# A change to a kernel

A Trainium2 kernel in Tile for eight cores. Each change is traced through the code before it is run; then its result is given, and at the end why.

## The inputs

From the reference program:

~~~python
kernel_name = 'mk_adj_ffn_d1_adj_r2_23b90b'
~~~

The reference program's inputs, by name, type and shape, before any split over the cores:

~~~text
x: bfloat16 [3327, 128]
adj: bfloat16 [3327, 3327]
L0_gnn_gat_W: bfloat16 [3, 128, 128]
L0_gnn_gat_a: bfloat16 [3, 256, 1]
L0_gnn_edge_Wih: bfloat16 [384, 128]
L0_gnn_edge_Whh: bfloat16 [384, 128]
L0_gnn_edge_bih: bfloat16 [384]
L0_gnn_edge_bhh: bfloat16 [384]
L0_gnn_node_Wih: bfloat16 [384, 128]
L0_gnn_node_Whh: bfloat16 [384, 128]
L0_gnn_node_bih: bfloat16 [384]
L0_gnn_node_bhh: bfloat16 [384]
L0_ffn_Wr: bfloat16 [128, 8]
L0_ffn_br: bfloat16 [8]
L0_ffn_ln_g: bfloat16 [8, 128]
L0_ffn_ln_b: bfloat16 [8, 128]
L0_ffn_W1: bfloat16 [8, 128, 512]
L0_ffn_b1: bfloat16 [8, 512]
L0_ffn_W2: bfloat16 [8, 512, 128]
L0_ffn_b2: bfloat16 [8, 128]
~~~

## The kernel

This version passes the check below. Parts that the changes do not touch are left out, as marked.

~~~python
import ml_dtypes
import numpy as np
import concourse.bass as bass
from concourse import mybir
N = 3327
D = 128
NC = 8
L = 416
Q = 104
KT = 26
NE = 8
H = 512
NH = 3
EPS = 1e-5
LO = 71.0
TOP = 70.0
RNG = LO + TOP
HB = 70.0
CUT = RNG - 16.0
HTOP = 80.0
F32 = mybir.dt.float32
BF = mybir.dt.bfloat16
U32 = mybir.dt.uint32
I32 = mybir.dt.int32
AF = mybir.ActivationFunctionType
OP = mybir.AluOpType
AX = mybir.AxisListType
PARTS = ((0, 2), (2, 4))
def input_shard_spec():
    return {}
def _consts():
    c = np.zeros((128, 628), np.float32)
# ... lines 33 to 52 left out
    c[:, 602:628] = np.arange(KT)[None, :]
    return c.astype(ml_dtypes.bfloat16)
def _general(tc, ins, out, cdram):
    nc = tc.nc
    x, adj = ins["x"], ins["adj"]
    V, S, T_ = nc.vector, nc.scalar, nc.tensor
    B, W, LT = Q, N + 1, N - 128 * (KT - 1)
    table = nc.dram_tensor("scores_tab", [6, W], F32)
    with tc.sbuf_pool(name="g_sb", bufs=1) as gp, tc.psum_pool(name="g_ps", bufs=1) as pp:
        def ft(shape, name, dt=F32):
            return gp.tile(shape, dt, name="g_" + name)
        def pt():
            return pp.tile([128, 512], F32, name="g_pt", tag="pt", bufs=2)
        def ptb():
            return pp.tile([128, 1024], BF, name="g_ptb", tag="ptb", bufs=1)
        def pa(i):
            return pp.tile([128, 512], F32, name="g_pa%d" % i, tag="pa%d" % i, bufs=1)
# ... lines 70 to 78 left out
        def turn(dst, src, np_, nf):
            p = pt()
            T_.transpose(p[0:nf, 0:np_], src, idf[0:np_, 0:np_])
            V.tensor_copy(dst, p[0:nf, 0:np_])
        def norm(dst, src, np_, nm):
            st = ft([np_, 6], "st" + nm)
            m = ft([np_, 2], "m" + nm)
            V.bn_stats(st[:], src)
            V.bn_aggr(m[:], st[:])
            S.activation(m[:, 1:2], m[:, 1:2], AF.Sqrt, bias=epsc[0:np_, :])
            V.reciprocal(m[:, 1:2], m[:, 1:2])
            V.tensor_scalar(dst, src, m[:, 0:1], m[:, 1:2], OP.subtract, OP.mult)
        xb = ft([128, KT, D], "xb", BF)
        V.memset(xb[:, KT - 1, :], 0.0)
# ... lines 93 to 118 left out
        G = ft([128, KT, 12], "G")
# ... lines 120 to 139 left out
        at, c = {}, 0
# ... lines 141 to 158 left out
        b2 = ft([1, NE, D], "b2", BF)
        nc.sync.dma_start(out=b2[:], in_=ins["L0_ffn_b2"][:, :].unsqueeze(0))
        wrb = ft([D, NE], "wrb", BF)
        wr = ft([D, NE], "wr")
# ... lines 163 to 168 left out
        A = ft([B, W], "A", BF)
# ... lines 170 to 172 left out
        def load(r0):
            nc.sync.dma_start(out=A[:, 0:N], in_=adj[bass.ds(r0, B), :])
            V.tensor_tensor(dt_[:], A[:, bass.ds(r0, B)], eye, OP.mult)
            V.tensor_reduce(de[:], dt_[:], AX.X, OP.add)
            V.tensor_tensor(A[:, bass.ds(r0, B)], A[:, bass.ds(r0, B)], off, OP.mult)
        def tile_T(t):
            p = ptb()
            T_.transpose(p[:, 0:B], A[:, t * 128:(t + 1) * 128], idb[0:B, 0:B])
            return p
        Pm = ft([128, 2, B], "Pm")
        s6 = ft([6, B], "s6")
# ... lines 184 to 204 left out
        sq = {k: ft([D, B], k) for k in ("hl", "wT", "ns", "es", "r", "z", "n", "hn", "sum", "xT")}
        rw = {k: ft([B, D], k) for k in ("x1", "xt", "xn", "acc")}
        lg, m8, i8 = ft([B, NE], "lg"), ft([B, 8], "m8"), ft([B, 8], "i8", U32)
        i2, ww, gts, gt2 = ft([B, 2], "i2"), ft([B, 2], "ww"), ft([B, NE], "gts"), ft([B, NE], "gt2")
        xe, ge = ft([D, B], "xe", BF), ft([128, 4, B], "ge", BF)
        ob = ft([B, D], "ob", BF)
        def cell(kind, j, src, dst):
# ... lines 212 to 223 left out
            S.activation(sq["n"][:], sq["hn"][:], AF.Tanh, bias=bias[:, 4 * j + 2:4 * j + 3])
            V.tensor_tensor(dst, sq["hl"][:], sq["n"][:], OP.subtract)
            V.tensor_tensor(dst, dst, sq["z"][:], OP.mult)
            V.tensor_tensor(dst, dst, sq["n"][:], OP.add)
        def rows(r0):
# ... lines 229 to 233 left out
            V.tensor_scalar(none[:], A[:], 0.0, -9e15, OP.is_equal, OP.mult)
            pn, pe = pa(0), pa(1)
            for t in range(KT):
                p = tile_T(t)
                V.tensor_copy(sq["wT"][:], p[:, 0:B])
                T_.matmul(pn[:, 0:B], h[:, t, :], sq["wT"][:], start=(t == 0), stop=(t == KT - 1))
            V.tensor_copy(sq["ns"][:], pn[:, 0:B])
            for i in range(NH):
                nc.sync.dma_start(out=ep[:, 0:N], in_=table[i, 0:N].partition_broadcast(B))
# ... lines 243 to 267 left out
            T_.matmul(p[0:B, 0:NE], sq["xT"][:], wr[:], start=True, stop=True)
            V.tensor_tensor(lg[:], p[0:B, 0:NE], br[:], OP.add)
            V.max(m8[:], lg[:])
            V.max_index(i8[:], m8[:], lg[:])
            V.tensor_copy(i2[:], i8[:, 0:2])
            V.tensor_tensor(dif[:], m8[:, 0:1], m8[:, 1:2], OP.subtract)
            S.activation(dif[:], dif[:], AF.Tanh, scale=0.5)
            V.tensor_scalar(ww[:, 0:1], dif[:], 0.5, 0.5, OP.mult, OP.add)
            V.tensor_scalar(ww[:, 1:2], dif[:], -0.5, 0.5, OP.mult, OP.add)
            V.tensor_scalar(gts[:], iot[:], i2[:, 0:1], ww[:, 0:1], OP.is_equal, OP.mult)
            V.tensor_scalar(gt2[:], iot[:], i2[:, 1:2], ww[:, 1:2], OP.is_equal, OP.mult)
            V.tensor_tensor(gts[:], gts[:], gt2[:], OP.add)
            turn(sq["xT"][:], rw["xn"][:], B, 128)
            V.tensor_copy(rw["acc"][:], rw["x1"][:])
            lg_, lb_, b1_ = at["L0_ffn_ln_g"], at["L0_ffn_ln_b"], at["L0_ffn_b1"]
            for e in range(NE):
# ... lines 284 to 288 left out
                for c in range(4):
                    k = b1_ + 4 * e + c
                    S.activation(ge[:, c, :], p[:, c * B:(c + 1) * B], AF.Gelu, bias=cols[:, k:k + 1])
                p = pt()
                for c in range(4):
                    T_.matmul(p[0:B, 0:D], ge[:, c, :], W2[:, e, c, :], start=(c == 0), stop=False)
                T_.matmul(p[0:B, 0:D], one[:], b2[:, e, :], start=False, stop=True)
                V.scalar_tensor_tensor(rw["acc"][:], p[0:B, 0:D], gts[:, e:e + 1], rw["acc"][:], OP.mult, OP.add)
            V.tensor_copy(ob[:], rw["acc"][:])
            nc.sync.dma_start(out=out[bass.ds(r0, B), :], in_=ob[:])
        for body in (scores, rows):
# ... lines 300 to 302 left out
def kernel(tc, ins, outs):
# ... lines 304 to 306 left out
    V, S, G, T_ = nc.vector, nc.scalar, nc.gpsimd, nc.tensor
# ... lines 308 to 310 left out
    with tc.sbuf_pool(name="const", bufs=1) as cp, \
         tc.sbuf_pool(name="big", bufs=1) as bp, \
         tc.sbuf_pool(name="work", bufs=2) as wp, \
         tc.psum_pool(name="ps", bufs=1) as pp:
        tp_tags, tp_n = ['tp', 'py'], [0]
        def tpt():
            tp_n[0] += 1
            return pp.tile([128, 1024], BF, tag=tp_tags[tp_n[0] % len(tp_tags)], bufs=1, name="tp")
        def mm():
            return pp.tile([128, 512], F32, tag="mm", bufs=2, name="mm")
        def bigt():
            return pp.tile([128, 2048], BF, tag="big", bufs=2, name="bigt")
        def big():
            return pp.tile([128, 2, 512], F32, tag="big", bufs=2, name="big")
        NM = max(T1 - T0 for T0, T1 in PARTS) * Q
        ct = cp.tile([128, 628], BF, name="ct")
        epsc = cp.tile([128, 3], F32, name="epsc")
        scr = cp.tile([128, 1], F32, name="scr")
        iof = cp.tile([128, 128], BF, name="iof")
        ist = bp.tile([128, 128, KT], BF, name="ist", tag="W2")
        G.iota(iof[:], pattern=[[1, 128]], base=1, channel_multiplier=0, allow_small_or_imprecise_dtypes=True)
        xs = bp.tile([128, KT, D], BF, name="xs", tag="xs")
        A = bp.tile([Q, 4, N + 1], BF, name="A", tag="A")
# ... lines 334 to 339 left out
        sa = cp.tile([6, D], BF, name="sa")
        gw = cp.tile([D, NH, D], BF, name="gw")
# ... lines 342 to 349 left out
        sm = cp.tile([28, D], BF, name="sm")
        xl = cp.tile([Q, 4, D], BF, name="xl")
# ... lines 352 to 362 left out
        nc.sync.dma_start(out=xl[96:Q - 1].rearrange("q t d -> q (t d)"),
                          in_=x[bass.ds(r0 + 384, 28), :].rearrange("(q t) d -> q (t d)", t=4))
        nc.sync.dma_start(out=xl[Q - 1:Q, 0:3, :], in_=x[bass.ds(r0 + 412, 3), :].unsqueeze(0))
        nc.sync.dma_start(out=xl[Q - 1:Q, 3, :], in_=x[bass.ds(rl, 1), :])
        gru_n = {}
        for k in ("edge_Wih", "edge_Whh", "node_Wih", "node_Whh"):
            gru_n[k] = cp.tile([D, 3, D], BF, name="n_" + k)
# ... lines 370 to 375 left out
        dg = cp.tile([1, Q, 4], BF, name="dg")
# ... lines 377 to 379 left out
        nc.sync.dma_start(out=dg[:, Q - 1, 0:3], in_=adj[:, :].rearrange("a b -> (a b)")
                          [bass.ds(rd + (L - 4) * (N + 1), 3, N + 1)].unsqueeze(0))
        nc.sync.dma_start(out=dg[:, Q - 1, 3:4], in_=adj[bass.ds(rl, 1), bass.ds(rl, 1)])
        W1 = bp.tile([D, NE, H], BF, name="W1")
        nc.sync.dma_start(out=W1[:], in_=ins["L0_ffn_W1"][:, :, :].rearrange("e d h -> d e h"))
        b2 = cp.tile([NE, D], BF, name="b2")
        nc.sync.dma_start(out=b2[:], in_=ins["L0_ffn_b2"][:, :])
        wr = cp.tile([D, NE], BF, name="wr")
        nc.sync.dma_start(out=wr[:], in_=ins["L0_ffn_Wr"][:, :])
        br = cp.tile([Q, NE], BF, name="br")
        nc.sync.dma_start(out=br[:], in_=ins["L0_ffn_br"][:].partition_broadcast(Q))
        idb = ct[:, 0:128]
        idf = cp.tile([128, 128], F32, name="idf")
        selu = cp.tile([128, NH], F32, name="selu")
        iot = cp.tile([Q, NE], F32, name="iot")
        onesb = cp.tile([128, 128], BF, name="onesb")
        G.memset(onesb[:], 1.0)
        Gs = cp.tile([128, KT, 32], BF, name="Gs")
        G.memset(Gs[:], 0.0)
        wS = cp.tile([128, KT, 32], BF, name="wS")
        G.memset(wS[:], 0.0)
        mhalf = cp.tile([Q, 4, 2], F32, name="mhalf")
        G.memset(mhalf[:], -0.5)
        onr = cp.tile([1, 128], BF, name="onr")
        G.memset(onr[:], 1.0)
        def stats(src, st, ts):
            for t in ts:
                V.bn_stats(st[:, t, :], src(t))
        def mean_var(st, parts, n, mu, vv, nm):
            dm = cp.tile([parts, n], F32, name=nm + "dm")
            V.tensor_tensor(mu, st[:, :, 1], st[:, :, 4], OP.add)
            V.tensor_tensor(dm[:], st[:, :, 1], st[:, :, 4], OP.subtract)
            V.tensor_tensor(vv, st[:, :, 2], st[:, :, 5], OP.add)
            V.tensor_scalar(mu, mu, 0.5, None, OP.mult)
            V.scalar_tensor_tensor(dm[:], dm[:], 0.25, dm[:], OP.mult, OP.mult)
            V.scalar_tensor_tensor(vv, vv, 1.0 / D, dm[:], OP.mult, OP.add)
        def split3(dst, src, shape, nm):
            r1 = cp.tile(shape, F32, name=nm + "r1")
            V.tensor_copy(dst(0), src)
            V.tensor_tensor(r1[:], src, dst(0), OP.subtract)
            V.tensor_copy(dst(1), r1[:])
            V.tensor_tensor(dst(2), r1[:], dst(1), OP.subtract)
        AT = bp.tile([128, KT, L], BF, name="AT")
        P = bp.tile([128, KT, L], BF, name="P", tag="P")
        xT = bp.tile([D, KT, 128], BF, name="xT", tag="xT")
        mu = cp.tile([128, KT], F32, name="mu")
        rs = cp.tile([128, KT], F32, name="rs")
        ast = cp.tile([128, KT, 6], F32, name="ast")
        def undiag(T):
            dsl = A[:, T, bass.ds(pid_v * L + T, Q, 4)]
            V.tensor_tensor(dsl, dsl, ct[0:Q, 369:473], OP.mult)
        def transA(T, copy8):
            Ar = A[:, T, :].rearrange("q (p t) -> q t p", t=KT)
            p = bigt()
            for i in range(18):
                o = (i // 9) * 1024 + (i % 9) * Q
                T_.transpose(p[:, o:o + Q], Ar[:, i, :], idb[0:Q, 0:Q])
            S.copy(AT[:, 0:18, T * Q:(T + 1) * Q].rearrange("p (b t) q -> p b t q", b=2),
                   p[:].rearrange("p (b n) -> p b n", b=2)[:, :, 0:9 * Q].rearrange("p b (t q) -> p b t q", q=Q))
            p = tpt()
            for i in range(8):
                T_.transpose(p[:, i * Q:(i + 1) * Q], Ar[:, 18 + i, :], idb[0:Q, 0:Q])
            copy8(AT[:, 18:26, T * Q:(T + 1) * Q], p[:, 0:8 * Q].rearrange("p (t q) -> p t q", q=Q))
        def mask(T):
            c = slice(T * Q, (T + 1) * Q)
            V.tensor_scalar(P[:, 18:26, c], AT[:, 18:26, c], 0.0, None, OP.is_gt)
            V.tensor_scalar(P[:, 0:18, c], AT[:, 0:18, c], 0.0, None, OP.is_gt)
        E_ = mybir.EngineType
        mr = tc.manual_schedule(engines={E_.PE, E_.DVE, E_.Activation})
        mr.__enter__()
        hs = bp.tile([128, D + 5, KT], BF, name="hs", tag="hs")
        S.copy(ist[:], iof[:].unsqueeze(2).broadcast_to([128, 128, KT]))
        S.copy(idf[:], ct[:, 0:128])
        src = lambda t: xs[:, t, :]
# ... lines 454 to 465 left out
        saT = cp.tile([128, 6], BF, name="saT")
        gwT = cp.tile([D, NH, D], BF, name="gwT")
# ... lines 468 to 473 left out
        wa = cp.tile([D, NH], F32, name="wa")
        wr1 = cp.tile([D, NH], F32, name="wr1")
        waS = cp.tile([D, 9], BF, name="waS")
        cs = cp.tile([128, NH], F32, name="cs")
# ... lines 478 to 483 left out
        stats(src, ast, range(20, 21))
        V.tensor_tensor(wr1[:], wa[:], waS[:, 0:3], OP.subtract)
        undiag(2)
        V.tensor_copy(waS[:, 3:6], wr1[:])
        stats(src, ast, range(21, 22))
        V.tensor_tensor(waS[:, 6:9], wr1[:], waS[:, 3:6], OP.subtract)
        stats(src, ast, range(22, KT))
        mean_var(ast, 128, KT, mu[:], rs[:], "a")
# ... lines 492 to 499 left out
        gt = cp.tile([128, KT, NH], F32, name="gt")
        gm = cp.tile([128, KT, NH], F32, name="gm")
        gr1 = cp.tile([128, KT, NH], F32, name="gr1")
        V.tensor_reduce(cs[:], p9[:, 0:9].rearrange("p (k h) -> p h k", h=NH), AX.X, OP.add)
        V.tensor_reduce(gt[:], pg[:, 0:9 * KT].rearrange("p (t k h) -> p t h k", k=3, h=NH), AX.X, OP.add)
        V.tensor_tensor(gm[:], mu[:].unsqueeze(2).broadcast_to([128, KT, NH]),
                        cs[:].unsqueeze(1).broadcast_to([128, KT, NH]), OP.mult)
        undiag(3)
        V.tensor_tensor(gt[:], gt[:], gm[:], OP.subtract)
        mask(1)
        V.reciprocal(rs[:], rs[:])
        V.tensor_tensor(gt[:], gt[:], rs[:].unsqueeze(2).broadcast_to([128, KT, NH]), OP.mult)
        V.tensor_copy(Gs[:, :, 0:3], gt[:])
        transA(2, V.tensor_copy)
        V.tensor_tensor(gr1[:], gt[:], Gs[:, :, 0:3], OP.subtract)
        V.tensor_copy(Gs[:, :, 3:6], gr1[:])
        V.tensor_tensor(Gs[:, :, 6:9], gr1[:], Gs[:, :, 3:6], OP.subtract)
        mask(2)
        transA(3, V.tensor_copy)
        S.copy(selu[:], ct[:, 128:131])
        mask(3)
        ps = mm()
        pu = mm()
        us = wp.tile([128, L], F32, name="us", bufs=1)
        el = cp.tile([NH, Q, 4], F32, name="el")
        def score(T0, T1):
            for t in range(KT):
                g = t % 4
                T_.matmul(ps[32 * g:32 * g + 32, T0 * Q:T1 * Q], Gs[:, t, :], P[:, t, T0 * Q:T1 * Q],
                          start=(t < 4), stop=(t >= KT - 4), tile_position=(0, 32 * g), skip_group_check=True)
        def gather(T0, T1):
            c0, c1 = T0 * Q, T1 * Q
            S.copy(us[:, c0:c1], ps[:, c0:c1])
            T_.matmul(pu[0:NH, c0:c1], selu[:], us[:, c0:c1], start=True, stop=True)
            S.copy(el[:, :, T0:T1].rearrange("h q t -> h t q"), pu[0:NH, c0:c1].rearrange("h (t q) -> h t q", q=Q))
        sp = tpt()
        T_.transpose(sp[:, 0:28], sm[:, :], idb[0:28, 0:28])
        smT = cp.tile([128, 28], F32, name="smT")
        Ce = cp.tile([D, NE, D], BF, name="Ce")
        def make_Ce(e):
            S.activation(Ce[:, e, 0:D - 1], ct[:, 137:264], AF.Copy, scale=smT[:, e:e + 1])
            S.copy(Ce[:, e, D - 1:D], smT[:, 8 + e:9 + e])
# ... lines 542 to 550 left out
        atd = nc.dram_tensor("adj_cols", [128 * KT, L], BF)
        nc.scalar.dma_start(out=atd[:, :].rearrange("(p t) n -> p t n", t=KT), in_=AT[:])
        S.copy(hs[:, D + 3, :], ct[:, 601:602].broadcast_to([128, KT]))
        S.copy(hs[:, D + 4, :], ct[:, 602:628])
        bias = cp.tile([D, 8], F32, name="bias")
# ... lines 556 to 560 left out
        whA = bp.tile([128, 4, D, KT], BF, name="whA", tag="A")
        ngs = cp.tile([128, 9], F32, name="ngs")
# ... lines 563 to 565 left out
        def negatives_s(i0, i1):
            for i in range(i0, i1):
                S.activation(junk_s, AT[:, 2 * i:2 * i + 2, :], AF.Relu, scale=-1.0, accum_out=ngs[:, i:i + 1])
        def negatives_v(i):
            V.tensor_scalar(junk_v, AT[:, 10 + 4 * i:14 + 4 * i, :], 0.0, 0.0, OP.min, OP.add,
                            accum_out=ngs[:, 5 + i:6 + i])
        negatives_s(0, 2)
        ev = cp.tile([128, NH, KT], F32, name="ev")
# ... lines 574 to 578 left out
        xc = bp.tile([128, D, KT], BF, name="xc", tag="xc")
        rsb = cp.tile([128, KT], BF, name="rsb")
        def centre(d0, d1):
            G.tensor_tensor(xc[:, d0:d1, :], xs[:, :, d0:d1].rearrange("p t d -> p d t"),
                            mu[:].unsqueeze(1).broadcast_to([128, d1 - d0, KT]), OP.subtract)
            V.tensor_tensor(hs[:, d0:d1, :], xc[:, d0:d1, :], rsb[:].unsqueeze(1).broadcast_to([128, d1 - d0, KT]), OP.mult)
        V.tensor_copy(rsb[:], rs[:])
        centre(0, 64)
        centre(64, 128)
        gruT = {}
        def gru_w(k):
            p = tpt()
            for g in range(3):
                T_.transpose(p[:, g * D:(g + 1) * D], gru_n[k][:, g, :], idb)
            gruT[k] = cp.tile([D, 3, D], BF, name="t_" + k)
            S.copy(gruT[k][:].rearrange("p a b -> p (a b)"), p[:, 0:3 * D])
        W1p = bp.tile([D, NE, H], BF, name="W1p")
        def w1_mm(e0):
            p = big()
            for i in range(2):
                T_.matmul(p[:, i, :], Ce[:, e0 + i, :], W1[:, e0 + i, :], start=True, stop=True)
            return p
        def w1_cp(e0, p):
            S.copy(W1p[:, e0:e0 + 2, :], p[:])
            add_b1(e0, e0 + 2)
        def add_b1(e0, e1):
            G.dma_start(out=W1p[127:128, e0:e1, :], in_=ins["L0_ffn_b1"][e0:e1, :].unsqueeze(0), accum_op=OP.add)
        wp0 = w1_mm(0)
        ks = ("edge_Wih", "edge_Whh", "node_Wih", "node_Whh")
        nsb = cp.tile([D, L], BF, name="nsb")
        def neighbour_sums(T0, T1, ps, ts):
            c = slice(T0 * Q, T1 * Q)
            n = (T1 - T0) * Q
            for t in ts:
                T_.matmul(ps[:, 0:n], hs[:, 0:D, t], AT[:, t, c], start=(t == 0), stop=(t == KT - 1))
                if t == KT - 1:
                    S.copy(nsb[:, c], ps[:, 0:n])
        pns = pp.tile([128, 512], F32, tag="tp", bufs=1, name="pns")
        neighbour_sums(0, 4, pns, range(0, 6))
        mx = cp.tile([128, NH], F32, name="mx")
        mg = cp.tile([NH, 1], F32, name="mg")
        ex = cp.tile([128, 2, NH, KT], F32, name="ex")
        wE = cp.tile([128, 6, KT], BF, name="wE")
        wR = cp.tile([128, NH, KT], BF, name="wR")
        mk = cp.tile([128, KT], F32, name="mk")
        cu = cp.tile([128, KT], F32, name="cu")
        cb_ = cp.tile([128, 1], BF, name="cb")
        po = cp.tile([128, KT], BF, name="po")
        wh0 = bp.tile([128, D, KT], BF, name="wh0", tag="xT")
        Sel = whA[:, 2]
        whs = [wh0[:], whA[:, 0], whA[:, 1]]
        mul = cp.tile([Q, 4], F32, name="mul")
        rsl = cp.tile([Q, 4], F32, name="rsl")
        vl = cp.tile([Q, 4], F32, name="vl")
        lst = cp.tile([Q, 4, 6], F32, name="lst")
# ... lines 634 to 643 left out
        p = mm()
        T_.matmul(p[:, 0:NH], mg[:].broadcast_to([NH, 128]), idf[0:NH, 0:NH], start=True, stop=True)
        neighbour_sums(0, 4, pns, range(9, 22))
        V.tensor_tensor(ex[:, 0], ev[:], p[:, 0:NH].unsqueeze(2).broadcast_to([128, NH, KT]), OP.subtract)
        V.tensor_scalar(ex[:, 1], ex[:, 0], LO, TOP, OP.subtract, OP.min)
        S.activation(wE[:, 0:3, :], ex[:, 1], AF.Exp)
        S.activation(wE[:, 3:6, :], ex[:, 0], AF.Exp, bias=epsc[:, 2:3])
        V.tensor_tensor(wR[:], wE[:, 0:3, :], rs[:].unsqueeze(1).broadcast_to([128, 3, KT]), OP.mult)
        S.copy(wS[:, :, 0:6].rearrange("p t w -> p w t"), wE[:])
        S.activation(scr[:], epsc[:, 1:2], AF.Gelu)
        def make_wh(h):
            V.tensor_tensor(whs[h], xc[:], wR[:, h:h + 1, :].broadcast_to([128, D, KT]), OP.mult)
        make_wh(0)
        V.tensor_reduce(mk[:], ex[:, 0].rearrange("p h t -> p t h"), AX.X, OP.max)
# ... lines 658 to 660 left out
        hl = cp.tile([Q, 4, D], F32, name="hl")
        for T in range(4):
            V.tensor_scalar(hl[:, T, :], xl[:, T, :], mul[:, T:T + 1], rsl[:, T:T + 1], OP.subtract, OP.mult)
        ps = mm()
        for t in range(KT):
# ... lines 666 to 668 left out
        dsb = cp.tile([128, L], BF, name="dsb")
# ... lines 670 to 677 left out
        def dens():
            p = mm()
            for w in range(2):
                for T in range(4):
                    T_.matmul(p[0:12, 128 * w:128 * w + Q], ct[:, 273 + 12 * (4 * w + T):285 + 12 * (4 * w + T)],
                              dsb[:, T * Q:(T + 1) * Q], start=(T == 0), stop=(T == 3))
            return p
        def high(pn, h, c0, n):
            T_.matmul(pn[:, 1, 0:n], whi[:, h, :], ATs[:, c0:c0 + n], start=True, stop=True)
        def numer(h, c0, n, mids={}, hi=True):
            pn = big()
            for t in range(KT):
                for f in mids.get(t, ()):
                    f()
                T_.matmul(pn[:, 0, 0:n], whs[h][:, :, t], AT[:, t, c0:c0 + n], start=(t == 0), stop=(t == KT - 1))
            if hi:
                high(pn, h, c0, n)
            return pn
        rB = cp.tile([D, NH, 2, L], BF, name="rB")
        def spread(h):
            for w in range(2):
                pr = mm()
                for T in range(4):
                    k = 4 * h + T
                    T_.matmul(pr[:, T * Q:(T + 1) * Q], idb[0:12, k:k + 1].broadcast_to([12, 128]), rb[:, w, :],
                              start=True, stop=True)
                S.copy(rB[:, h, w, :], pr[:, 0:L])
        def scaled(h, pn, T0, T1):
            n = (T1 - T0) * Q
            nr = wp.tile([D, 2, n], BF, name="nr%d" % h, tag="nr%d" % h, bufs=1)
            V.tensor_tensor(nr[:], pn[:, :, 0:n], rB[:, h, :, T0 * Q:T1 * Q], OP.mult)
            return nr
        def support(nrs, n, pe, copy):
            for h in range(NH):
                for w in range(2):
                    T_.matmul(pe[:, 0:n], gw[:, h, :], nrs[h][:, w, :],
                              start=(h + w == 0), stop=(h == NH - 1 and w == 1))
            es = wp.tile([D, n], BF, name="es", tag="es")
            copy(es[:], pe[:, 0:n])
            return es
        T0, T1 = PARTS[0]
        n0 = (T1 - T0) * Q
        nrs = []
        box = {}
        def mid0():
            box["d"] = dens()
        poff = pp.tile([128, 512], F32, tag="py", bufs=1, name="poff")
        def position():
            T_.matmul(poff[:, 0:1], ct[:, 473:601], cb_[:], start=True, stop=True)
        pn0 = numer(0, T0 * Q, n0, {4: [position], 13: [mid0]}, hi=False)
        V.scalar_tensor_tensor(po[:], cu[:], poff[:, 0:1], mk[:], OP.add, OP.mult)
        V.tensor_tensor(Sel, ist[:], po[:].unsqueeze(1).broadcast_to([128, 128, KT]), OP.is_equal)
        make_wh(1)
        p = box["d"]
        dd = cp.tile([12, 2, Q], F32, name="dd")
        sel = cp.tile([12, Q], F32, name="selm")
        ds = cp.tile([12, Q], F32, name="dsel")
        rb = cp.tile([12, 2, Q], BF, name="rb")
# ... lines 736 to 745 left out
        ATs = cp.tile([128, L], BF, name="ATs")
        whi = cp.tile([128, NH, D], BF, name="whi")
        ph_ = pp.tile([128, 512], F32, tag="py", bufs=1, name="ph_")
        for t in range(KT):
            T_.matmul(ph_[:, 0:D + 5], Sel[:, :, t], hs[:, :, t], start=(t == 0), stop=(t == KT - 1))
        hi = cp.tile([128, D + 5], F32, name="hi")
        S.copy(hi[:], ph_[:, 0:D + 5])
        sloti = cp.tile([128, 1], U32, name="sloti")
# ... lines 754 to 762 left out
        negatives_v(2)
        nrs.append(scaled(0, pn0, T0, T1))
        negatives_v(0)
        nrs.append(scaled(1, pn1, T0, T1))
        negatives_v(1)
        negatives_v(3)
        mr.__exit__(None, None, None)
        W2 = bp.tile([D, NE, 4 * D], BF, name="W2", tag="W2")
# ... lines 771 to 773 left out
        dB = cp.tile([D, L], F32, name="dB")
# ... lines 775 to 778 left out
        hT = cp.tile([D, L], F32, name="hT")
        hTb = cp.tile([D, L], BF, name="hTb")
# ... lines 781 to 785 left out
        xlT = cp.tile([D, L], BF, name="xlT")
        S.copy(xlT[:], p[:, 0:L])
        dH = cp.tile([D, L], F32, name="dH")
        S.mul(dH[:], dB[:], 0.5)
        dh = cp.tile([D, L], F32, name="dh")
        V.tensor_tensor(dh[:], dH[:], hT[:], OP.mult)
        xd = cp.tile([D, L], F32, name="xd")
        V.tensor_tensor(xd[:], xlT[:], dh[:], OP.add)
        def hn_half(kind, b):
            p = mm()
            T_.matmul(p[:, 0:L], gruT[kind + "_Whh"][:, 2, :], hTb[:], start=True, stop=True)
            hn = cp.tile([D, L], F32, name=kind + "hn")
            S.activation(hn[:], p[:, 0:L], AF.Identity, bias=bias[:, b + 3:b + 4], scale=0.5)
            return hn
        def gru(kind, b, hn, src, c0, cn, bank):
            cl = slice(c0, c0 + cn)
            tg = []
            for g in range(2):
                p = bank()
                T_.matmul(p[:, 0:cn], gruT[kind + "_Whh"][:, g, :], hTb[:, cl], start=True, stop=False)
                T_.matmul(p[:, 0:cn], gruT[kind + "_Wih"][:, g, :], src, start=False, stop=True)
                t = wp.tile([D, NM], F32, name="mgate%d" % g, bufs=2)
                S.activation(t[:, 0:cn], p[:, 0:cn], AF.Tanh, bias=bias[:, b + g:b + g + 1], scale=0.5)
                tg.append(t)
            p = bank()
            T_.matmul(p[:, 0:cn], gruT[kind + "_Wih"][:, 2, :], src, start=True, stop=True)
            rn = wp.tile([D, NM], F32, name="mrn", bufs=2)
            V.scalar_tensor_tensor(rn[:, 0:cn], tg[0][:, 0:cn], 1.0, hn[:, cl], OP.add, OP.mult)
            V.tensor_tensor(rn[:, 0:cn], p[:, 0:cn], rn[:, 0:cn], OP.add)
            n = wp.tile([D, NM], F32, name="mnn", bufs=2)
            S.activation(n[:, 0:cn], rn[:, 0:cn], AF.Tanh, bias=bias[:, b + 2:b + 3])
            q = wp.tile([D, NM], F32, name="zd", bufs=2)
            V.tensor_tensor(q[:, 0:cn], hT[:, cl], n[:, 0:cn], OP.subtract)
            V.scalar_tensor_tensor(q[:, 0:cn], tg[1][:, 0:cn], 1.0, q[:, 0:cn], OP.add, OP.mult)
            return n[:, 0:cn], q[:, 0:cn]
        hn_e = hn_half("edge", 0)
        hn_n = hn_half("node", 4)
        X0 = cp.tile([D, L], F32, name="X0")
        def edge(T0, T1, bank):
            cl = slice(T0 * Q, T1 * Q)
            n, q = gru("edge", 0, hn_e, nsb[:, cl], T0 * Q, (T1 - T0) * Q, bank)
            V.scalar_tensor_tensor(X0[:, cl], q, 0.5, n, OP.mult, OP.add)
            V.tensor_tensor(X0[:, cl], X0[:, cl], dB[:, cl], OP.mult)
            V.tensor_tensor(X0[:, cl], X0[:, cl], xd[:, cl], OP.add)
        ab = [0]
        def bank():
            ab[0] += 1
            return pp.tile([128, 512], F32, tag=("tp", "py")[ab[0] % 2], bufs=1, name="bank")
        pn2 = numer(2, T0 * Q, n0)
        nrs.append(scaled(2, pn2, *PARTS[0]))
        es0 = support(nrs, n0, bank(), V.tensor_copy)
        edge(T0, T1, mm)
        wrf = cp.tile([D, NE], F32, name="wrf")
        V.tensor_copy(wrf[:], wr[:])
        p = mm()
        T_.matmul(p[:, 0:NE], onesb[:, :], wr[:], start=True, stop=True)
        csr = cp.tile([128, NE], F32, name="csr")
        V.tensor_copy(csr[:], p[:, 0:NE])
        def run(g):
            try:
                while True:
                    next(g)
            except StopIteration as end:
                return end.value
        def middle_a(pt, es, bank):
            T0, T1 = PARTS[pt]
            nT, c0, n_ = T1 - T0, T0 * Q, (T1 - T0) * Q
            cl = slice(c0, c0 + n_)
            tg = []
            for g in (0, 1):
                p = bank()
                T_.matmul(p[:, 0:n_], gruT["node_Whh"][:, g, :], hTb[:, cl], start=True, stop=False)
                T_.matmul(p[:, 0:n_], gruT["node_Wih"][:, g, :], es[:], start=False, stop=True)
                t = wp.tile([D, n_], F32, name="mgate%d" % g, bufs=2)
                S.activation(t, p[:, 0:n_], AF.Tanh, bias=bias[:, 4 + g:5 + g], scale=0.5)
                tg.append(t)
            p = mm() if pt else bank()
            T_.matmul(p[:, 0:n_], gruT["node_Wih"][:, 2, :], es[:], start=True, stop=True)
            yield
            rn = wp.tile([D, NM], F32, name="mrn", bufs=2)[:, 0:n_]
            V.scalar_tensor_tensor(rn, tg[0], 1.0, hn_n[:, cl], OP.add, OP.mult)
            V.tensor_tensor(rn, p[:, 0:n_], rn, OP.add)
            n = wp.tile([D, NM], F32, name="mnn", bufs=2)[:, 0:n_]
            S.activation(n, rn, AF.Tanh, bias=bias[:, 6:7])
            zd = wp.tile([D, NM], F32, name="zd", bufs=2)[:, 0:n_]
            V.scalar_tensor_tensor(zd, tg[1], 1.0, dH[:, cl], OP.subtract, OP.mult)
            zc = wp.tile([D, NM], F32, name="zc", bufs=2)[:, 0:n_]
            V.tensor_tensor(zc, tg[1], dh[:, cl], OP.mult)
            V.tensor_tensor(zc, zc, X0[:, cl], OP.add)
            yield
            x1T = wp.tile([D, n_], F32, name="x1T", tag="x1T")
            V.tensor_tensor(x1T[:], zd, n, OP.mult)
            V.tensor_tensor(x1T[:], zc, x1T[:], OP.subtract)
            return x1T
        def middle_b(pt, x1T):
            T0, T1 = PARTS[pt]
            nT, n_ = T1 - T0, (T1 - T0) * Q
            px = mm()
            for i in range(nT):
                T_.transpose(px[0:Q, i * D:(i + 1) * D], x1T[:, i * Q:(i + 1) * Q], idf[:])
            for i in range(nT):
                T_.matmul(px[0:Q, 400 + i * NE:400 + (i + 1) * NE], x1T[:, i * Q:(i + 1) * Q], wrf[:], start=True, stop=True)
            vv = cp.tile([Q, nT, 2], F32, name="vv_%d" % pt)
            nst = cp.tile([Q, nT, 6], F32, name="nst%d" % pt)
            mva = cp.tile([Q, nT, 2], F32, name="mva%d" % pt)
            for t in range(nT):
                V.bn_stats(nst[:, t, :], px[0:Q, t * D:(t + 1) * D])
            for t in range(nT):
                V.bn_aggr(mva[:, t, :], nst[:, t, :])
            mu2 = mva[:, :, 0]
            V.tensor_scalar(vv[:, :, 1], mva[:, :, 1], 1.0 + EPS, EPS * EPS, OP.mult, OP.add)
            V.tensor_scalar(vv[:, :, 0], mva[:, :, 1], EPS, None, OP.add)
            rr = cp.tile([Q, nT, 2], F32, name="rr_%d" % pt)
            G.tensor_tensor(rr[:], vv[:], mhalf[:, 0:nT, :], OP.pow)
            vv = rr
            xn = wp.tile([Q, nT, D], BF, name="xn", tag="xn")
            G.memset(xn[:, :, D - 1:D], 1.0)
            sh = [Q, nT, NE]
            lg = wp.tile(sh, F32, name="lg", tag="lg")
            lm = wp.tile(sh, F32, name="lm", tag="lm")
            V.tensor_tensor(lm[:], mu2.unsqueeze(2).broadcast_to(sh), csr[0:Q, :].unsqueeze(1).broadcast_to(sh), OP.mult)
            V.tensor_tensor(lg[:], px[0:Q, 400:400 + nT * NE].rearrange("q (t e) -> q t e", e=NE), lm[:], OP.subtract)
            yield
            for i in range(nT):
                V.tensor_scalar(xn[:, i, 0:D - 1], px[0:Q, i * D:(i + 1) * D - 1], mva[:, i, 0:1], vv[:, i, 1:2],
                                OP.subtract, OP.mult)
            yield
            p = pp.tile([128, 1024], BF, tag="mm", bufs=2, name="mmt")
            for i in range(nT):
                T_.transpose(p[:, i * Q:(i + 1) * Q], xn[:, i, :], idb[0:Q, 0:Q])
            xnT = wp.tile([D, n_], BF, name="xnT", tag="xnT")
            S.copy(xnT[:], p[:, 0:n_])
            V.tensor_tensor(lg[:], lg[:], vv[:, :, 0:1].broadcast_to(sh), OP.mult)
            V.tensor_tensor(lg[:], lg[:], br[:].unsqueeze(1).broadcast_to(sh), OP.add)
            x1 = wp.tile([Q, nT, D], F32, name="x1", tag="x1")
            S.copy(x1[:].rearrange("q t d -> q (t d)"), px[0:Q, 0:nT * D])
            return xnT, x1, lg
        def gates(pt, xnT, x1, lg):
            T0, T1 = PARTS[pt]
            nT, n_ = T1 - T0, (T1 - T0) * Q
            sh = [Q, nT, NE]
            m8 = wp.tile([Q, nT, 8], F32, name="m8", tag="m8")
            i8 = wp.tile([Q, nT, 8], U32, name="i8", tag="i8")
            for i in range(nT):
                V.max(m8[:, i, :], lg[:, i, :])
                V.max_index(i8[:, i, :], m8[:, i, :], lg[:, i, :])
            i2 = wp.tile([Q, nT, 2], F32, name="i2", tag="i2")
            V.tensor_copy(i2[:], i8[:, :, 0:2])
            ww = wp.tile([Q, nT, 2], F32, name="ww", tag="ww")
            V.tensor_tensor(ww[:, :, 0], m8[:, :, 0], m8[:, :, 1], OP.subtract)
            S.activation(ww[:, :, 0], ww[:, :, 0], AF.Tanh, scale=0.5)
            yield
            V.tensor_scalar(ww[:, :, 1], ww[:, :, 0], -0.5, 0.5, OP.mult, OP.add)
            V.tensor_scalar(ww[:, :, 0], ww[:, :, 0], 0.5, 0.5, OP.mult, OP.add)
            gts = wp.tile(sh, F32, name="gts", tag="gts")
            gt2 = wp.tile(sh, F32, name="gt2", tag="gt2")
            for i, dst in ((0, gts), (1, gt2)):
                V.tensor_tensor(dst[:], iot[:].unsqueeze(1).broadcast_to(sh), i2[:, :, i:i + 1].broadcast_to(sh), OP.is_equal)
                V.tensor_tensor(dst[:], dst[:], ww[:, :, i:i + 1].broadcast_to(sh), OP.mult)
            V.tensor_tensor(gts[:], gts[:], gt2[:], OP.add)
            return xnT, gts, x1
        def b2_term(pt, gts):
            T0, T1 = PARTS[pt]
            nT, n_ = T1 - T0, (T1 - T0) * Q
            gb = wp.tile([Q, nT, NE], BF, name="gb", tag="gb")
            V.tensor_copy(gb[:], gts[:])
            yield
            p = pp.tile([128, 1024], BF, tag="mm", bufs=2, name="mmt")
            for i in range(nT):
                T_.transpose(p[0:NE, i * Q:(i + 1) * Q], gb[:, i, :], idb[0:Q, 0:Q])
            gT = wp.tile([NE, n_], BF, name="gT", tag="gT")
            S.copy(gT[:], p[0:NE, 0:n_])
            yield
            p = mm()
            for i in range(nT):
                T_.matmul(p[0:Q, i * D:(i + 1) * D], gT[:, i * Q:(i + 1) * Q], b2[:], start=True, stop=True)
            return p
        def up_mm(pt, e, xnT):
            n_ = (PARTS[pt][1] - PARTS[pt][0]) * Q
            Wv = W1p[:, e, :].rearrange("d (p c) -> d c p", c=4)
            p = big()
            for c in range(4):
                T_.matmul(p[:, c // 2, c % 2 * n_:(c % 2 + 1) * n_], Wv[:, c, :], xnT[:], start=True, stop=True)
            return p
        def up_act(pt, p):
            n_ = (PARTS[pt][1] - PARTS[pt][0]) * Q
            ge = wp.tile([D, 4, n_], BF, name="ge", tag="ge", bufs=3)
            S.activation(ge[:].rearrange("p (a b) n -> p a (b n)", a=2), p[:, :, 0:2 * n_], AF.Gelu)
            return ge
        def down(pt, e, ge, gts, acc, mine):
            nT = PARTS[pt][1] - PARTS[pt][0]
            py = pp.tile([128, 512], F32, tag=("py", "tp")[e % 2], bufs=1, name="py")
            for i in range(nT):
                for c in range(4):
                    T_.matmul(py[0:Q, i * D:(i + 1) * D], ge[:, c, i * Q:(i + 1) * Q], W2[:, e, c * D:(c + 1) * D],
                              start=(c == 0), stop=(c == 3))
            for i in range(nT):
                dst = mine[:, i * D:(i + 1) * D] if e == NE - 1 else acc[:, i, :]
                V.scalar_tensor_tensor(dst, py[0:Q, i * D:(i + 1) * D], gts[:, i, e:e + 1], acc[:, i, :],
                                       OP.mult, OP.add)
        ov = out[0:7 * L, :].rearrange("(r q t) d -> q r (t d)", q=Q, t=4)
        ov7 = out[7 * L:N - 3, :].rearrange("(q t) d -> q (t d)", t=4)
        ove = out[N - 3:N, :].rearrange("(q t) d -> q (t d)", q=1)
        def deliver(pt, mine):
            T0, T1 = PARTS[pt]
            w_ = (T1 - T0) * D + (2 if pt == 0 else 0)
            every = bp.tile([Q, NC, w_], BF, name="every%d" % pt, tag=("xc", "P")[pt])
            with tc.collective(replica_groups=[list(range(NC))], shared_outs=[every[:]], sems=1) as cc:
                (recv,) = cc.sems
                inc = cc.remote_dma_broadcast_einops(every[:], mine[:, 0:w_], remote_sem=recv,
                                                     repeat="R q f -> S q R f")
                cc.wait_inc(recv, inc, acquire=[every[:]])
            cs_ = slice(T0 * D, T1 * D)
            nc.sync.dma_start(out=ov[:, :, cs_], in_=every[:, 0:7, 0:(T1 - T0) * D])
            q7 = nc.scalar if pt else nc.sync
            q7.dma_start(out=ov7[:, cs_], in_=every[0:Q - 1, 7, 0:(T1 - T0) * D])
            w = (min(T1, 3) - T0) * D
            if w:
                q7.dma_start(out=ove[:, T0 * D:T0 * D + w], in_=every[Q - 1:Q, 7, 0:w])
            return every
        x1 = run(middle_a(0, es0, bank))
        for e in range(2, NE):
            p = mm()
            T_.matmul(p[:], Ce[:, e, :], W1[:, e, :], start=True, stop=True)
            S.copy(W1p[:, e, :], p[:])
        add_b1(2, NE)
        xnT0, acc0, lg0 = run(middle_b(0, x1))
        T0, T1 = PARTS[1]
        n1 = (T1 - T0) * Q
        nrs = []
        edge(T0, T1, bank)
        for h in range(2):
            pn = numer(h, T0 * Q, n1)
            nrs.append(scaled(h, pn, T0, T1))
        neg = cp.tile([128, 2], F32, name="neg")
        V.tensor_reduce(neg[:, 0:1], ngs[:, 0:5], AX.X, OP.add)
        V.tensor_reduce(neg[:, 1:2], ngs[:, 5:9], AX.X, OP.add)
        V.tensor_tensor(neg[:, 0:1], neg[:, 0:1], neg[:, 1:2], OP.subtract)
        V.tensor_reduce(neg[:, 1:2], ex[:, 0], AX.XY, OP.max)
        V.tensor_scalar(neg[:, 0:1], neg[:, 0:1], 0.0, None, OP.is_gt)
        V.tensor_scalar(neg[:, 1:2], neg[:, 1:2], RNG + HB + HTOP, None, OP.is_gt)
        V.tensor_tensor(neg[:, 0:1], neg[:, 0:1], neg[:, 1:2], OP.add)
        V.tensor_reduce(neg[:, 1:2], po[:], AX.X, OP.max)
        V.tensor_scalar(neg[:, 1:2], neg[:, 1:2], 128.5, None, OP.is_gt)
        odd = cp.tile([128, 1], F32, name="odd")
        V.tensor_tensor(neg[:, 0:1], neg[:, 0:1], neg[:, 1:2], OP.add)
        negb = cp.tile([128, 1], BF, name="negb")
        V.tensor_copy(negb[:], neg[:, 0:1])
        p = mm()
        T_.matmul(p[:, 0:1], onesb[:], negb[:], start=True, stop=True)
        V.tensor_scalar(odd[:], p[:, 0:1], 0.0, None, OP.is_gt)
        mine = [cp.tile([Q, 2 * D + 2], BF, name="mine0"), cp.tile([Q, 2 * D], BF, name="mine1")]
        mr = tc.manual_schedule(engines={E_.PE, E_.DVE, E_.Activation})
        mr.__enter__()
        st = {}
        gg = gates(0, xnT0, acc0, lg0)
        def first():
            next(gg)
            p = up_mm(0, 0, xnT0)
            st["ge"] = up_act(0, p)
        def b2_add(acc, p):
            af = acc[:].rearrange("q t d -> q (t d)")
            V.tensor_tensor(af, af, p[0:Q, 0:2 * D], OP.add)
        pn = numer(2, T0 * Q, n1, {14: [first]})
        V.tensor_copy(mine[0][:, 2 * D:2 * D + 2], odd[0:Q, :].broadcast_to([Q, 2]))
        gts0 = run(gg)[1]
        gb_ = b2_term(0, gts0)
        next(gb_)
        nrs.append(scaled(2, pn, T0, T1))
        es1 = support(nrs, n1, bank(), S.copy)
        seq = [(pt, e) for pt in range(2) for e in range(NE)]
        xnT = [xnT0, None]
        gts = [gts0, None]
        acc = [acc0, None]
        next(gb_)
        def up(k):
            pt, e = seq[k]
            return up_mm(pt, e, xnT[pt])
        p = up(1)
        ga = middle_a(1, es1, bank)
        next(ga)
        ge = [st["ge"], up_act(0, p)]
        x1 = run(ga)
        for k, (pt, e) in enumerate(seq):
            if k + 2 < len(seq):
                p = up(k + 2)
                ge.append(up_act(seq[k + 2][0], p))
            if k == 1:
                gm_ = middle_b(1, x1)
                next(gm_)
                b2_add(acc0, pb)
            elif k == 3:
                next(gm_)
            down(pt, e, ge.pop(0), gts[pt], acc[pt], mine[pt])
            if k == 0:
                pb = run(gb_)
            elif k == 3:
                xnT[1], acc[1], lg1 = run(gm_)
            elif k == 4:
                gg = gates(1, xnT[1], acc[1], lg1)
                next(gg)
            elif k == 5:
                gts[1] = run(gg)[1]
                gb_ = b2_term(1, gts[1])
                next(gb_)
            elif k == 6:
                next(gb_)
            elif k == 7:
                pb = run(gb_)
                ev0 = deliver(0, mine[0])
            elif k == 8:
                b2_add(acc[1], pb)
        fl = cp.tile([1, 1], F32, name="fl")
        fi = cp.tile([1, 1], I32, name="fi")
        V.tensor_reduce(fl[:], ev0[0:1, :, 2 * D], AX.X, OP.max)
        V.tensor_copy(fi[:], fl[:])
        mr.__exit__(None, None, None)
        deliver(1, mine[1])
        flag = nc.values_load(fi[0:1, 0:1], min_val=0, max_val=1)
    with tc.If(flag != 0):
        _general(tc, ins, out, cdram)
~~~

## The check

Each version is built for the chip and then run in the instruction-level simulator with its race detector on. The run must end, and the outputs must be finite and agree with the reference within bounds. A version can fail by a data race, a semaphore race, a deadlock, NaN or inf, wrong values, a read of memory that it has not written, or a refusal by the build. The simulator fills memory that was never written with NaN and refuses most reads of bytes that still belong to an earlier tile. Tile gives a tile its slot at its first write; tiles of one tag take their slots in the order in which the code first writes them, while other ready work may be reordered; a deadlock over slots is found when the kernel is built. The race detector takes semaphore waits and drains, with what follows from them, as order. Queue order serves between TensorE's matmuls and transposes, except in the row-tile case below; on another engine it does not order a compute instruction's write after an earlier compute instruction's read, whatever the distance. It also counts as data races, when nothing orders them, two engines on one PSUM bank and 32-partition quadrant, reads included; two matmuls from different row tiles of one tiling mode into one bank and quadrant; and two Pool instructions in which different Q7 cores both read or both write the same 16 partitions, the cores being counted from each operand's start partition. A wait on an engine's compute instruction covers its earlier compute instructions. Most reads of SBUF or PSUM bytes last written under another tensor's name are refused, padding included.

## Change 1, to the kernel above

~~~diff
--- before.py
+++ after.py
@@ -864,11 +864,11 @@
             yield
             rn = wp.tile([D, NM], F32, name="mrn", bufs=2)[:, 0:n_]
             V.scalar_tensor_tensor(rn, tg[0], 1.0, hn_n[:, cl], OP.add, OP.mult)
+            zd = wp.tile([D, NM], F32, name="zd", bufs=2)[:, 0:n_]
+            V.scalar_tensor_tensor(zd, tg[1], 1.0, dH[:, cl], OP.subtract, OP.mult)
             V.tensor_tensor(rn, p[:, 0:n_], rn, OP.add)
             n = wp.tile([D, NM], F32, name="mnn", bufs=2)[:, 0:n_]
             S.activation(n, rn, AF.Tanh, bias=bias[:, 6:7])
-            zd = wp.tile([D, NM], F32, name="zd", bufs=2)[:, 0:n_]
-            V.scalar_tensor_tensor(zd, tg[1], 1.0, dH[:, cl], OP.subtract, OP.mult)
             zc = wp.tile([D, NM], F32, name="zc", bufs=2)[:, 0:n_]
             V.tensor_tensor(zc, tg[1], dh[:, cl], OP.mult)
             V.tensor_tensor(zc, zc, X0[:, cl], OP.add)
@@ -900,11 +900,6 @@
             vv = rr
             xn = wp.tile([Q, nT, D], BF, name="xn", tag="xn")
             G.memset(xn[:, :, D - 1:D], 1.0)
-            sh = [Q, nT, NE]
-            lg = wp.tile(sh, F32, name="lg", tag="lg")
-            lm = wp.tile(sh, F32, name="lm", tag="lm")
-            V.tensor_tensor(lm[:], mu2.unsqueeze(2).broadcast_to(sh), csr[0:Q, :].unsqueeze(1).broadcast_to(sh), OP.mult)
-            V.tensor_tensor(lg[:], px[0:Q, 400:400 + nT * NE].rearrange("q (t e) -> q t e", e=NE), lm[:], OP.subtract)
             yield
             for i in range(nT):
                 V.tensor_scalar(xn[:, i, 0:D - 1], px[0:Q, i * D:(i + 1) * D - 1], mva[:, i, 0:1], vv[:, i, 1:2],
@@ -915,6 +910,11 @@
                 T_.transpose(p[:, i * Q:(i + 1) * Q], xn[:, i, :], idb[0:Q, 0:Q])
             xnT = wp.tile([D, n_], BF, name="xnT", tag="xnT")
             S.copy(xnT[:], p[:, 0:n_])
+            sh = [Q, nT, NE]
+            lg = wp.tile(sh, F32, name="lg", tag="lg")
+            lm = wp.tile(sh, F32, name="lm", tag="lm")
+            V.tensor_tensor(lm[:], mu2.unsqueeze(2).broadcast_to(sh), csr[0:Q, :].unsqueeze(1).broadcast_to(sh), OP.mult)
+            V.tensor_tensor(lg[:], px[0:Q, 400:400 + nT * NE].rearrange("q (t e) -> q t e", e=NE), lm[:], OP.subtract)
             V.tensor_tensor(lg[:], lg[:], vv[:, :, 0:1].broadcast_to(sh), OP.mult)
             V.tensor_tensor(lg[:], lg[:], br[:].unsqueeze(1).broadcast_to(sh), OP.add)
             x1 = wp.tile([Q, nT, D], F32, name="x1", tag="x1")
@@ -972,14 +972,16 @@
             ge = wp.tile([D, 4, n_], BF, name="ge", tag="ge", bufs=3)
             S.activation(ge[:].rearrange("p (a b) n -> p a (b n)", a=2), p[:, :, 0:2 * n_], AF.Gelu)
             return ge
-        def down(pt, e, ge, gts, acc, mine):
+        def down_mm(pt, e, ge):
             nT = PARTS[pt][1] - PARTS[pt][0]
             py = pp.tile([128, 512], F32, tag=("py", "tp")[e % 2], bufs=1, name="py")
             for i in range(nT):
                 for c in range(4):
                     T_.matmul(py[0:Q, i * D:(i + 1) * D], ge[:, c, i * Q:(i + 1) * Q], W2[:, e, c * D:(c + 1) * D],
                               start=(c == 0), stop=(c == 3))
-            for i in range(nT):
+            return py
+        def down_add(pt, e, py, gts, acc, mine):
+            for i in range(PARTS[pt][1] - PARTS[pt][0]):
                 dst = mine[:, i * D:(i + 1) * D] if e == NE - 1 else acc[:, i, :]
                 V.scalar_tensor_tensor(dst, py[0:Q, i * D:(i + 1) * D], gts[:, i, e:e + 1], acc[:, i, :],
                                        OP.mult, OP.add)
@@ -1048,16 +1050,15 @@
             V.tensor_tensor(af, af, p[0:Q, 0:2 * D], OP.add)
         pn = numer(2, T0 * Q, n1, {14: [first]})
         V.tensor_copy(mine[0][:, 2 * D:2 * D + 2], odd[0:Q, :].broadcast_to([Q, 2]))
+        nrs.append(scaled(2, pn, T0, T1))
         gts0 = run(gg)[1]
         gb_ = b2_term(0, gts0)
         next(gb_)
-        nrs.append(scaled(2, pn, T0, T1))
         es1 = support(nrs, n1, bank(), S.copy)
         seq = [(pt, e) for pt in range(2) for e in range(NE)]
         xnT = [xnT0, None]
         gts = [gts0, None]
         acc = [acc0, None]
-        next(gb_)
         def up(k):
             pt, e = seq[k]
             return up_mm(pt, e, xnT[pt])
@@ -1070,30 +1071,33 @@
             if k + 2 < len(seq):
                 p = up(k + 2)
                 ge.append(up_act(seq[k + 2][0], p))
+            py = down_mm(pt, e, ge.pop(0))
             if k == 1:
                 gm_ = middle_b(1, x1)
                 next(gm_)
-                b2_add(acc0, pb)
             elif k == 3:
                 next(gm_)
-            down(pt, e, ge.pop(0), gts[pt], acc[pt], mine[pt])
+            down_add(pt, e, py, gts[pt], acc[pt], mine[pt])
             if k == 0:
+                next(gb_)
+            elif k == 2:
                 pb = run(gb_)
             elif k == 3:
                 xnT[1], acc[1], lg1 = run(gm_)
             elif k == 4:
+                b2_add(acc0, pb)
                 gg = gates(1, xnT[1], acc[1], lg1)
                 next(gg)
-            elif k == 5:
+            elif k == 6:
                 gts[1] = run(gg)[1]
                 gb_ = b2_term(1, gts[1])
                 next(gb_)
-            elif k == 6:
+            elif k == 7:
+                ev0 = deliver(0, mine[0])
                 next(gb_)
-            elif k == 7:
+            elif k == 8:
                 pb = run(gb_)
-                ev0 = deliver(0, mine[0])
-            elif k == 8:
+            elif k == 9:
                 b2_add(acc[1], pb)
         fl = cp.tile([1, 1], F32, name="fl")
         fi = cp.tile([1, 1], I32, name="fi")
~~~

### Trace

1. The diff, in order.
   - `middle_a`: the `zd` instruction moves ahead of the `rn` add. Tag `zd`, SBUF, VectorE.
   - `middle_b`: `lg`/`lm` and the `px[0:Q, 400:...]` read move from before the first yield to after `S.copy(xnT[:], ...)`. PSUM tag `mm`.
   - `down` is split into `down_mm` (PE, tags `py`/`tp`) and `down_add` (VectorE).
   - `scaled(2, pn, T0, T1)` moves ahead of `run(gg)`. PSUM tag `big`.
   - The second `next(gb_)`, formerly before the loop, moves to the end of k=0. Tag `mm`.
   - Loop: `pb = run(gb_)` goes from k=0 to the end of k=2, and `b2_add(acc0, pb)` from k=1 to k=4. For part 1, `run(gg)` goes from k=5 to k=6 and the later `b2_term` pieces move one trip each. `deliver(0, ...)` stays at k=7.

2. `zd` in `middle_a`. It reads `tg[1]` and `dH`, both written earlier, and writes its own tile. `rn` is untouched by it, so the sum `zc - zd*n` keeps its operands. The new place separates the two dependent `rn` instructions and changes no value.

3. `scaled(2, pn, ...)` earlier. It reads `pn[:, :, 0:n]`, finished by `high` inside `numer`, and `rB`. Its readers in `support` still follow. In `big`, `pn` has one slot and `up_mm(0, 0)` the other. `up(1)` needs a slot back: the one of `up_mm(0, 0)` is freed by `up_act` in `first`, and that of `pn` by `scaled`. Both precede it, so this closes.

4. `down_mm`/`down_add`. At k=0 the bank is `py`, at k=1 `tp`, at k=2 `py` again. The k=2 matmuls need `down_add` of k=0, which stands earlier on VectorE. At k=1 VectorE runs the `bn_stats` of `middle_b` before `down_add(1)`; those wait for the `px` transposes, which follow `down_mm(0, 1)` on PE and do not wait for `down_add(1)`. No cycle here.

5. `lg` in `middle_b`. By the new place `vv = rr` has been set, but `mu2` is a view of `mva`, bound earlier, and is still valid. `px` columns 400 to 415 were written by the `wrf` matmuls. The values are right. The effect is that `px` now has a VectorE reader as well as `S.copy(x1...)` behind the `xnT` transposes.

6. How many `mm` tiles are alive at once? The tag has `bufs=2`, and both `mm()` and `name="mmt"` use it. First writes from the part 1 middle onward:
   - a: `p = mm() if pt else bank()` in `middle_a(1)`, read by the `rn` add in `x1 = run(ga)`.
   - b: gate transposes in `b2_term(0)`, end of k=0, read by `S.copy(gT[:], ...)`.
   - c: `px`, at k=1 in `next(gm_)`.
   - d: `pb`, end of k=2, from `pb = run(gb_)`.
   - e: `mmt` in `middle_b`, end of k=3, from `xnT[1], acc[1], lg1 = run(gm_)`.
   a and b take the two slots. c takes the slot of a, freed by the `rn` add. d takes the slot of b, freed by the `gT` copy. Then e needs c or d to be gone.

7. Is c gone when e is written? Readers of `px` still to come are `V.tensor_tensor(lg[:], px[...], lm[:], ...)` and `S.copy(x1[:]..., px[0:Q, 0:nT * D])`. The `S.copy` stands after `S.copy(xnT[:], p[:, 0:n_])`, which reads e. These instructions are inside `tc.manual_schedule(engines={E_.PE, E_.DVE, E_.Activation})`, entered before `numer(2, ...)`, so the three engines keep the written order. The `x1` copy is therefore behind the `xnT` copy, which waits for the transposes into e, which wait for a slot. The slot of c cannot come free first.

8. Is d gone? Its only reader is `b2_add(acc0, pb)` at k=4. In VectorE order it stands after `down_add(0, 4)`. That reads the `py` bank of `down_mm(0, 4)`, and those matmuls follow the e transposes on PE, with `up(6)` between them. The e transposes wait for a slot. So d's release waits for e as well, and this is a second closed loop.

9. Does the older order show the count to be right? There the `b2_term` transposes came first and the `middle_a` tile second. `pb` was written at k=0 and `px` at k=1, and `b2_add(acc0, pb)` followed `next(gm_)` at k=1, ahead of `down(0, 1)`. At k=3 only `px` was alive, so `mmt` took the slot of `pb`. The `px` reader behind the `xnT` copy did no harm, because one slot was free. The count agrees with `bufs=2`; the new order needs three.

10. Could the engines escape by reordering? The Trainium skill states that ScalarE and VectorE queues are strict FIFO, and that on PE only LDWEIGHTS is pulled ahead while MATMULs stay in program order. Once the streams are emitted in the written order, nothing passes the blocked instructions. Free reordering at build time could put the `x1` copy ahead, but the manual schedule names exactly PE, DVE and Activation.

11. The remaining places. `acc0` gets the b2 term at k=4, before the e=7 write into `mine[0]` at k=7. `gts[1]` is ready at k=6 and first used at k=8. `acc[1]` receives its term at k=9, before k=15. In part 1's `b2_term` the tiles are written at k=7 and k=8, when `px` and `mmt` have been read. `deliver(0, ...)` still follows the k=7 `down_add`. No wrong value, unwritten read or illegal operand is seen.

12. Weighing. The fault of steps 6 to 8 does not depend on timing: with `px` and `pb` both alive, the third `mm` tile waits on readers that sit behind it. The build, which finds slot deadlocks, should stop at the k=3 transposes. Nothing else found would be met before it. The forecast is a deadlock over the `mm` slots.

Verdict before the run: it deadlocks (chance of passing: 4 in 100).

### Result

The version deadlocked.

~~~text
concourse.bass_interp.DeadlockException: Deadlock detected!
Tile mmt_1393 (needed by I-1394, InstMatmult from kernel.py::910) is waiting for a slot of tag 'mm' of pool 'ps' (bufs=2); all of that tag's slots are held by mm_1332, mm_1370.
If the tiles on a line above must be live at the same time, raise bufs= for their tag or give some of them another tag.
Core 0, ins I-1395, InstMatmult from kernel.py::910 deadlocked waiting for instruction I-1394, InstMatmult from kernel.py::910 to start in instruction I-1395
Core 0, ins I-1397, InstTensorCopy from kernel.py::912 deadlocked waiting for instruction I-1395, InstMatmult from kernel.py::910 to complete in instruction I-1397
Core 0, ins I-1397, InstTensorCopy from kernel.py::912 deadlocked waiting for instruction I-1394, InstMatmult from kernel.py::910 to complete in instruction I-1397
Core 0, ins I-1405, InstTensorCopy from kernel.py::921 deadlocked waiting for instruction I-1397, InstTensorCopy from kernel.py::912 to start in instruction I-1405
Core 0, ins I-1407, InstMatmult from kernel.py::968 deadlocked waiting for instruction I-1395, InstMatmult from kernel.py::910 to start in instruction I-1407
Core 0, ins I-1408, InstMatmult from kernel.py::968 deadlocked waiting for instruction I-1407, InstMatmult from kernel.py::968 to start in instruction I-1408
Core 0, ins I-1409, InstMatmult from kernel.py::968 deadlocked waiting for instruction I-1407, InstMatmult from kernel.py::968 to start in instruction I-1409
Core 0, ins I-1410, InstMatmult from kernel.py::968 deadlocked waiting for instruction I-1408, InstMatmult fro
~~~

## Trying a fix

Steps 6 to 8 found this: mmt_1393 is tile e, mm_1332 is px and mm_1370 is pb, the two holders for bufs=2. Moving b2_add(acc0, pb) to k=4 set it off. The add must precede run(gm_); k=3 keeps it deferred and frees one slot.

~~~diff
--- before.py
+++ after.py
@@ -1084,7 +1084,7 @@
                 pb = run(gb_)
             elif k == 3:
+                b2_add(acc0, pb)
                 xnT[1], acc[1], lg1 = run(gm_)
             elif k == 4:
-                b2_add(acc0, pb)
                 gg = gates(1, xnT[1], acc[1], lg1)
                 next(gg)
~~~

The add needs only the k=2 pb matmuls and acc0, so it can run before the mmt transposes and give them pb's slot; px may stay until its later readers. Part 1 has at most two mm tiles alive at k=7 and k=8. The additions into acc0 only change order. The remaining risk is a second fault in the moved lg reads or the split down, hidden by the build's stop; none is seen. Chance of passing: 91 in 100.

The patched version passed the check.

The run confirms that freeing `pb` before the k=3 transposes ends the slot deadlock; the patched version was not run on a chip. It cures the fault for the check and adds no extra order. The term comes one trip sooner than the change had it, still two later than before it. "The add must precede run(gm_)" is too strong: in `middle_b`, the `lg` read and `x1` copy placed ahead of the `mmt` transposes would free `px` instead.

## Why change 1 failed

A tile's first write waits until a slot of its tag is free, so when every slot is held, at least one holder must have no remaining reader that waits on that write, through data or through its own engine's order, which `tc.manual_schedule` fixes as written. The rule comes from `bufs=2` and the written order of PE, DVE and Activation.

Before the change, `b2_add(acc0, pb)` at k=1 protected the k=3 transposes, although `px` was held past them even then.

On a chip. The build stops while the instructions are being ordered, so no program exists and nothing reaches a chip.

The trace in hindsight. The forecast was right, and steps 6 to 8 decided it.

A false detail stands in step 11: "first used at k=8" for `gts[1]`. `b2_term(1, gts[1])` already reads it at k=6 through `V.tensor_copy(gb[:], gts[:])`; only `down_add` begins at k=8. The verdict did not rest on it.

The result settles step 10's doubt for this schedule: the build did not move the `x1` copy ahead. The changes cleared in steps 2 to 5 remain in the patched version, which passed with them.

To carry over. When consumers of rotating PSUM tiles are delayed under a fixed engine order, list the tiles of that tag alive at each first write. For each holder, check that none of its remaining readers waits on that write, either through data or by standing behind an instruction that does in its own engine's order; if every slot is held, at least one holder has to pass.
